# A change to a kernel

A Trainium2 kernel in raw Bass for eight cores. Each change is traced through the code before it is run; then its result is given, and at the end why.

## The inputs

From the reference program:

~~~python
kernel_name = 'mk_prb_d1_jaxref_1024_ab427d'
def setup_inputs(seed: int = 0):
    np.random.seed(seed)
    _w = jnp.asarray
    def _L0_attn_setup():
        import jax, jax.numpy as jnp
        import numpy as np
        import math
        D_MODEL = 1024
        EMB = 1024
        key = jax.random.key(seed)
        ks = jax.random.split(key, 9)
        s = 1.0 / math.sqrt(EMB)
        x = jax.random.normal(ks[0], (4, 2048, EMB), dtype=jnp.float32)
        W1 = jax.random.uniform(ks[1], (EMB, EMB), minval=-s, maxval=s)
        b1 = jax.random.uniform(ks[2], (EMB,), minval=-s, maxval=s)
        W2 = jax.random.uniform(ks[3], (EMB, EMB), minval=-s, maxval=s)
        b2 = jax.random.uniform(ks[4], (EMB,), minval=-s, maxval=s)
        W3 = jax.random.uniform(ks[5], (EMB, EMB), minval=-s, maxval=s)
        b3 = jax.random.uniform(ks[6], (EMB,), minval=-s, maxval=s)
        W4 = jax.random.uniform(ks[7], (EMB, EMB), minval=-s, maxval=s)
        b4 = jax.random.uniform(ks[8], (EMB,), minval=-s, maxval=s)
        return {'x': x, 'W1': W1, 'b1': b1, 'W2': W2, 'b2': b2, 'W3': W3, 'b3': b3, 'W4': W4, 'b4': b4}
    _L0_attn_in = _L0_attn_setup()
    def _L0_ffn_setup():
        import jax, jax.numpy as jnp
        import numpy as np
        OUT_FEATURES = 512
        IN_FEATURES = 512
        def _unfold_tt(G1, G2):
            W = jnp.einsum('abcd,cefg->abefdg', G1, G2)
            return W.reshape(OUT_FEATURES, IN_FEATURES)
        key = jax.random.key(seed)
        ks = jax.random.split(key, 5)
        std = np.sqrt(2.0 / IN_FEATURES).astype(np.float32)
        x = jax.random.normal(ks[0], (8, 4096, 2 * IN_FEATURES), dtype=jnp.float32)
        G1_R = jax.random.uniform(ks[1], (1, 32, 4, 32), jnp.float32, -std, std)
        G2_R = jax.random.uniform(ks[2], (4, 16, 1, 16), jnp.float32, -std, std)
        G1_I = jax.random.uniform(ks[3], (1, 32, 4, 32), jnp.float32, -std, std)
        G2_I = jax.random.uniform(ks[4], (4, 16, 1, 16), jnp.float32, -std, std)
        bias_real = jnp.zeros((OUT_FEATURES,), jnp.float32)
        bias_imag = jnp.zeros((OUT_FEATURES,), jnp.float32)
        return {'x': x, 'G1_R': G1_R, 'G2_R': G2_R, 'G1_I': G1_I, 'G2_I': G2_I, 'bias_real': bias_real, 'bias_imag': bias_imag}
    _L0_ffn_in = _L0_ffn_setup()
    _d = {
        "L0_attn_x": _L0_attn_in["x"],
        "L0_attn_W1": _L0_attn_in["W1"],
        "L0_attn_b1": _L0_attn_in["b1"],
        "L0_attn_W2": _L0_attn_in["W2"],
        "L0_attn_b2": _L0_attn_in["b2"],
        "L0_attn_W3": _L0_attn_in["W3"],
        "L0_attn_b3": _L0_attn_in["b3"],
        "L0_attn_W4": _L0_attn_in["W4"],
        "L0_attn_b4": _L0_attn_in["b4"],
        "L0_ffn_G1_R": _L0_ffn_in["G1_R"],
        "L0_ffn_G2_R": _L0_ffn_in["G2_R"],
        "L0_ffn_G1_I": _L0_ffn_in["G1_I"],
        "L0_ffn_G2_I": _L0_ffn_in["G2_I"],
        "L0_ffn_bias_real": _L0_ffn_in["bias_real"],
        "L0_ffn_bias_imag": _L0_ffn_in["bias_imag"],
    }
    _x0 = _d["L0_attn_x"]
    _d["L0_attn_x"] = jax.random.normal(jax.random.fold_in(jax.random.key(seed), 1), (8, 4096, 1024), dtype=_x0.dtype)
    del _x0
    return _d
~~~

## The kernel

This version passes the check below. Parts that the changes do not touch are left out, as marked.

~~~python
import numpy as np
import concourse.bass as bass
import concourse.mybir as mybir
from concourse.bass_utils import run_bass_kernel_spmd
from contextlib import ExitStack
F32 = mybir.dt.float32
BF16 = mybir.dt.bfloat16
AF = mybir.ActivationFunctionType
ALU = mybir.AluOpType
AX = mybir.AxisListType
D = 1024
NCORES = 8
SCALE = 0.03125
T = 4096
# ... lines 15 to 21 stand in the diff
    x_d = nc.dram_tensor("x", [T, D], F32, kind="ExternalInput").ap()
    w1_d = nc.dram_tensor("W1", [D, D], F32, kind="ExternalInput").ap()
    b1_d = nc.dram_tensor("b1", [D], F32, kind="ExternalInput").ap()
    w2_d = nc.dram_tensor("W2", [D, D], F32, kind="ExternalInput").ap()
    b2_d = nc.dram_tensor("b2", [D], F32, kind="ExternalInput").ap()
    w3_d = nc.dram_tensor("W3", [D, D], F32, kind="ExternalInput").ap()
    b3_d = nc.dram_tensor("b3", [D], F32, kind="ExternalInput").ap()
    w4_d = nc.dram_tensor("W4", [D, D], F32, kind="ExternalInput").ap()
    b4_d = nc.dram_tensor("b4", [D], F32, kind="ExternalInput").ap()
    g1r_d = nc.dram_tensor("G1R", [1, 32, 4, 32], F32, kind="ExternalInput").ap()
    g2r_d = nc.dram_tensor("G2R", [4, 16, 1, 16], F32, kind="ExternalInput").ap()
    g1i_d = nc.dram_tensor("G1I", [1, 32, 4, 32], F32, kind="ExternalInput").ap()
    g2i_d = nc.dram_tensor("G2I", [4, 16, 1, 16], F32, kind="ExternalInput").ap()
# ... lines 35 to 41 stand in the diff
    V = E(nc.sbuf_tensor("V", [128, NT, D], BF16))
    A = E(nc.sbuf_tensor("A", [128, 8, D], BF16))
    Wf = E(nc.sbuf_tensor("Wf", [128, 4, 1536], BF16))
    S = E(nc.sbuf_tensor("S", [128, 2048], F32))
    Et = E(nc.sbuf_tensor("Et", [128, 4096], BF16))
    ET = E(nc.sbuf_tensor("ET", [128, 2, 32, 128], BF16))
    GT = E(nc.sbuf_tensor("GT", [128, 8, 512], BF16))
    xr = E(nc.sbuf_tensor("xr", [128, 2, D], F32))
    cb = E(nc.sbuf_tensor("cb", [128, D], F32))
# ... lines 51 to 57 stand in the diff
    rstd = E(nc.sbuf_tensor("rstd", [128, NT], F32))
    nmr = E(nc.sbuf_tensor("nmr", [128, NT], F32))
    c2 = E(nc.sbuf_tensor("c2", [128, NT], F32))
    mx8 = E(nc.sbuf_tensor("mx8", [128, 8], F32))
    mxv = E(nc.sbuf_tensor("mxv", [128, 1], F32))
    mxr = E(nc.sbuf_tensor("mxr", [128, 1], F32))
    rraw = E(nc.sbuf_tensor("rraw", [128, 1], F32))
    rrow = E(nc.sbuf_tensor("rrow", [128, 1], F32))
    ngm = E(nc.sbuf_tensor("ngm", [128, 1], F32))
    r8 = E(nc.sbuf_tensor("r8", [128, 2, 2], F32))
# ... lines 68 to 79 stand in the diff
    bn2 = XS[:, 1, 96:112].bitcast(F32).rearrange("p (s n) -> p s n", s=4)
    vep = XS[:, 1, 112:120].bitcast(F32).unsqueeze(2)
    sd1 = XS[:, 1, 120:128].bitcast(F32).unsqueeze(2)
# ... lines 83 to 94 stand in the diff
    ring = E(nc.psum_tensor("ring", [128, 2048], F32))
    po = E(nc.psum_tensor("po", [128, 1024], F32))
    pf = E(nc.psum_tensor("pf", [128, 1024], F32))
# ... lines 98 to 127 stand in the diff
    def sq_xn(k):
        return 8 + k if k < AFOLD + 2 else 24 + k
    def sq_w2(m):
        return AFOLD + 10 + m
    def sq_w1(m):
# ... lines 133 to 173 stand in the diff
        e.dma_start(xr[:, 1, :], x_d[rows(1), :]).then_inc(d_xr[1], 16)
        for i in range(NT):
            if i == 0:
                e.wait_ge(s_vmm, NT)
            elif i >= 2:
                e.wait_ge(s_pv, i - 1)
            for h in (1, 0):
                e.wait_ge(s_exp, 2 * i + 2 - h)
                e.dma_start_transpose(
                    ET[:, i % 2, 16 * h:16 * h + 16, :],
                    Et[:, 2048 * h:2048 * (h + 1)]).then_inc(d_t[h], 16)
            if i >= 1:
                o = i - 1
                e.wait_ge(s_cmb, o + 1)
                e.dma_start(out_d[rows(o), :], xr[:, o % 2, :]).then_inc(d_out[o % 2], 16)
                if i + 1 < NT:
                    e.wait_ge(d_out[o % 2], 16 * (o // 2 + 1))
                    e.dma_start(xr[:, o % 2, :], x_d[rows(i + 1), :]
                                ).then_inc(d_xr[o % 2], 16)
        o = NT - 1
        for h in range(2):
            e.wait_ge(s_cmb, NT + h)
            e.dma_start(out_d[rows(o), h * 512:(h + 1) * 512],
                        xr[:, o % 2, h * 512:(h + 1) * 512]).then_inc(d_out[o % 2], 16)
        e.wait_ge(d_out[0], 16 * (NT // 2))
        e.wait_ge(d_out[1], 16 * (NT // 2 + 1))
    def gpsimd_program(e):
        e.memset(ident[:, :], 0.0).then_inc(s_id, 1)
        e.wait_ge(s_id, 1)
# ... lines 203 to 231 stand in the diff
        e.tensor_tensor(Wf[:, :, 512:1024], Wf[:, :, 512:1024], Wf[:, :, 0:512],
                        ALU.subtract).then_inc(s_wsum, 1)
        e.wait_ge(s_cbe, 2)
        for i in range(NT):
            if i == 0:
                e.wait_ge(s_pt[0], sq_xn(NT - 2) // 2 + 1)
                e.wait_ge(s_pt[1], sq_xn(NT - 1) // 2 + 1)
            else:
                e.wait_ge(s_k1, i)
            e.tensor_tensor(XS[:, :, :], XT[:, 0:4, rows(i)], XT[:, 4:8, rows(i)],
                            ALU.add).then_inc(s_xs, 1)
            e.wait_ge(s_rraw, i + 1)
            e.tensor_tensor(xr[:, i % 2, :], xr[:, i % 2, :], cb[:, :],
                            ALU.add).then_inc(s_cba, 1)
    def vector_program(e):
        def stats(k):
            s = k % 4
            e.wait_ge(d_xg[k % 3], 16 * (k // 3 + 1))
            e.bn_stats(bn6[:, s, 0:6], xg[k % 3][:, 0:512]).then_inc(s_bns, 1)
            e.bn_stats(bn6[:, s, 6:12], xg[k % 3][:, 512:1024]).then_inc(s_bns, 1)
            e.wait_ge(s_bns, 2 * k + 2)
            e.bn_aggr(bn2[:, s, :], bn6[:, s, :]).then_inc(s_bna, 1)
            e.wait_ge(s_bna, k + 1)
            e.tensor_scalar_add(vep[:, s, :], bn2[:, s, 1:2], 1e-5).then_inc(s_vep, 1)
        def shift(k):
            e.wait_ge(s_rstd, k + 1)
            e.tensor_scalar(nmr[:, k:k + 1], bn2[:, k % 4, 0:1], rstd[:, k:k + 1], -1.0,
                            ALU.mult, ALU.mult).then_inc(s_nmr, 1)
        def evict_xn(k):
            e.wait_ge(s_xtp, k + 1)
            e.tensor_copy(XT[:, :, rows(k)], pt[0]).then_inc(s_pt[0], 1)
        def step(k):
            if k + 3 < NT:
                shift(k + 3)
            if k + 2 < NT and k % 2 == 0:
# ... lines 267 to 303 stand in the diff
            e.wait_ge(s_w2tp, m + 1)
            e.tensor_copy(W2T[:, :, rows(m)], pt[0]).then_inc(s_pt[0], 1)
        e.wait_ge(s_w1tp, 1)
        e.tensor_copy(wring[0], pt[0]).then_inc(s_pt[0], 1)
        e.wait_ge(s_cm, 1)
        e.tensor_copy(cc[:, :], bank[3][:, 0:9]).then_inc(s_c, 1)
        for m in (2, 4, 6):
            e.wait_ge(s_w1tp, m + 1)
            e.wait_ge(s_am, m - 1)
            e.tensor_copy(wring[0], pt[0]).then_inc(s_pt[0], 1)
        e.wait_ge(s_ubm, 8)
        e.tensor_copy(ub[:, :], ring[:, 1024:2048]).then_inc(s_ub, 1)
        e.wait_ge(s_ub, 1)
# ... lines 317 to 322 stand in the diff
                        ALU.mult, ALU.add).then_inc(s_c2, 1)
        def add_k12(i):
            s = i % 2
            e.wait_ge(s_cba, i + 1)
            e.wait_ge(s_k2, i + 1)
            e.tensor_add(xr[:, s, 512:1024], xr[:, s, 512:1024], pf[:, 512:1024]
                         ).then_inc(s_add2, 1)
            e.wait_ge(s_k1, i + 1)
            e.wait_ge(s_add2, i + 1)
            both = xr[:, s, :].rearrange("p (h n) -> p h n", h=2)
            e.tensor_add(both, both, pf[:, 0:512].unsqueeze(1).broadcast_to([128, 2, 512])
                         ).then_inc(s_add1, 1)
        def sub_k3(i):
            s = i % 2
            e.wait_ge(s_k3, i + 1)
            e.wait_ge(s_add1, i + 1)
            e.tensor_sub(xr[:, s, 0:512], xr[:, s, 0:512], pf[:, 512:1024]
                         ).then_inc(s_add3, 1)
        def combine(o):
            e.wait_ge(s_exp, 2 * o + 2)
            e.reduce_sum(rsm[:, :], r8[:, o % 2, :], axis=AX.X).then_inc(s_rs, 1)
            e.wait_ge(s_rs, o + 1)
            e.reciprocal(rrv[:, :], rsm[:, :]).then_inc(s_rr, 1)
            e.wait_ge(s_rr, o + 1)
            e.wait_ge(s_add3, o + 1)
        e.wait_ge(s_nsc, 1)
        e.wait_ge(s_c2, 1)
        for i in range(NT):
            for tb in range(NTB):
                e.wait_ge(s_smm, NTB * i + tb + 1)
                e.reduce_max(mx8[:, tb:tb + 1], bank[tb % 4], axis=AX.X).then_inc(s_smx, 1)
                if tb == (6 if i == 1 else 2) and i >= 1:
                    sub_k3(i - 1)
                if tb == 6:
                    e.wait_ge(d_xr[i % 2], 16 * (i // 2 + 1))
                    e.scalar_tensor_tensor(junk[:, :], xr[:, i % 2, :], 1.0, ub[:, :],
                                           ALU.mult, ALU.mult,
                                           accum_out=rraw[:, :]).then_inc(s_rraw, 1)
                    e.wait_ge(s_rraw, i + 1)
                    e.tensor_scalar(rrow[:, :], rraw[:, :], rstd[:, i:i + 1],
                                    c2[:, i:i + 1], ALU.mult, ALU.add).then_inc(s_rrow, 1)
            e.wait_ge(s_smx, NTB * (i + 1))
            e.reduce_max(mxv[:, :], mx8[:, :], axis=AX.X).then_inc(s_mxc, 1)
            e.wait_ge(s_mxc, i + 1)
            e.wait_ge(s_rrow, i + 1)
            e.tensor_add(mxr[:, :], mxv[:, :], rrow[:, :]).then_inc(s_mxr, 1)
            e.wait_ge(s_mxr, i + 1)
            if i >= 1:
                e.wait_ge(s_exp, 2 * i)
            e.scalar_tensor_tensor(ngm[:, :], mxr[:, :], rrow[:, 0:1], nsc[:, :],
                                   ALU.subtract, ALU.mult).then_inc(s_ngm, 1)
            add_k12(i)
            if i >= 1:
                o = i - 1
                combine(o)
                e.wait_ge(s_pv, o + 1)
                e.scalar_tensor_tensor(xr[:, o % 2, :], po[:, :], rrv[:, 0:1],
                                       xr[:, o % 2, :], ALU.mult, ALU.add).then_inc(s_cmb, 1)
        o = NT - 1
        sub_k3(o)
        combine(o)
        for h in range(2):
            hs = slice(h * 512, (h + 1) * 512)
            e.wait_ge(s_pvl, h + 1)
            e.scalar_tensor_tensor(xr[:, o % 2, hs], po[:, hs], rrv[:, 0:1],
                                   xr[:, o % 2, hs], ALU.mult, ALU.add).then_inc(s_cmb, 1)
    def scalar_program(e):
        def ln_rstd(k):
            e.wait_ge(s_vep, k + 1)
            e.activation(sd1[:, k % 4, :], vep[:, k % 4, :], AF.Ln).then_inc(s_ln, 1)
            e.wait_ge(s_ln, k + 1)
            e.activation(rstd[:, k:k + 1], sd1[:, k % 4, :], AF.Exp,
                         scale=-0.5).then_inc(s_rstd, 1)
        def evict_xn(k):
            e.wait_ge(s_xtp, k + 1)
            e.activation(XT[:, :, rows(k)], pt[1], AF.Identity).then_inc(s_pt[1], 1)
        def evict_v(k):
            e.wait_ge(s_vmm, k + 1)
            e.activation(V[:, k, :], big[(k + 1) % 2][:, :], AF.Identity).then_inc(s_vev, 1)
        def step(k):
            if k >= 1 and k != AFOLD:
                evict_v(k - 1)
            if k + 2 < NT and k % 2 == 1:
                evict_xn(k + 2)
            if k + 4 < NT:
                ln_rstd(k + 4)
        def evict_g(g):
            for c in range(8):
# ... lines 411 to 437 stand in the diff
            step(k)
        evict_v(AFOLD - 1)
        for m in (1, 3, 5, 7):
            e.wait_ge(s_w2tp, m + 1)
            e.activation(W2T[:, :, rows(m)], pt[1], AF.Identity).then_inc(s_pt[1], 1)
        for m in (1, 3, 5, 7):
            e.wait_ge(s_w1tp, m + 1)
            if m >= 2:
                e.wait_ge(s_am, m - 1)
            e.activation(wring[1], pt[1], AF.Identity).then_inc(s_pt[1], 1)
            for n in (m - 1, m):
                e.wait_ge(s_am, n + 1)
                e.activation(A[:, n, :], big[(n + 1) % 2][:, :], AF.Identity).then_inc(s_ae, 1)
        for k in range(AFOLD, NT - 1):
            step(k)
            if k == NT - 2:
                evict_g(0)
        evict_v(NT - 2)
        evict_v(NT - 1)
        for i in range(NT):
            for tb in range(4):
                e.wait_ge(s_smx, NTB * i + tb + 1)
                if i >= 1 and tb == 0:
                    e.wait_ge(s_exp, 2 * i)
                e.activation(S[:, tb * 512:(tb + 1) * 512], bank[tb],
                             AF.Identity).then_inc(s_scp, 1)
            e.wait_ge(s_ngm, i + 1)
            if i >= 1:
                e.wait_ge(d_t[1], 16 * i)
            e.activation(Et[:, 2048:4096], ring[:, :], AF.Exp, bias=ngm[:, 0:1],
                         scale=SCALE, accum_out=r8[:, i % 2, 1:2]).then_inc(s_exp, 1)
            if i >= 1:
                e.wait_ge(d_t[0], 16 * i)
            e.wait_ge(s_scp, 4 * i + 4)
            e.activation(Et[:, 0:2048], S[:, :], AF.Exp, bias=ngm[:, 0:1],
                         scale=SCALE, accum_out=r8[:, i % 2, 0:1]).then_inc(s_exp, 1)
            if i % 4 == 3 and i + 1 < NT:
                evict_g(i // 4 + 1)
    def tensor_program(e):
        def group(q, src, done, m):
            if q >= 2:
                e.wait_ge(s_pt[q % 2], q // 2)
            for j in range(8):
                tp = e.transpose(pt[q % 2][:, j, :], src(j), ident[:, :])
            tp.then_inc(done, 1)
        def w3_tps(m):
            e.wait_ge(d_w3[m // 2], 16)
            group(m, lambda j: W3raw[:, m, rows(j)], s_w3tp, m)
        def xn_tps(k):
            e.wait_ge(s_lnap, k + 1)
            group(sq_xn(k), lambda j: xnn[k % 2][:, rows(j)], s_xtp, k)
        def w2_tps(m):
            group(sq_w2(m), lambda j: W2raw[:, m, rows(j)], s_w2tp, m)
        def w1_tps(m):
            group(sq_w1(m), lambda j: W1raw[:, m, rows(j)], s_w1tp, m)
        def v_tile(k):
# ... lines 494 to 502 stand in the diff
                e.wait_ge(s_vev, k - 1)
            for h in range(2):
                for j in range(8):
                    mm = e.matmul(big[(k + 1) % 2][:, h * 512:(h + 1) * 512],
                                  XT[:, j, rows(k)], W34[:, j, h * 512:(h + 1) * 512],
                                  start=(j == 0), stop=(j == 7))
            mm.then_inc(s_vmm, 1)
        def g_group(g):
            for c in range(8):
                if c >= 4:
                    e.wait_ge(s_gev, 8 * g + c - 3)
                elif g >= 1:
                    e.wait_ge(s_exp, 2 * (4 * g - 1) + 1)
                elif c == 0:
                    e.wait_ge(s_ae, 8)
                    e.wait_ge(s_pt[0], sq_xn(NT - 2) // 2 + 1)
                    e.wait_ge(s_pt[1], sq_xn(NT - 1) // 2 + 1)
                    e.wait_ge(s_ub, 1)
                for k in range(8):
                    mm = e.matmul(bank[c % 4], A[:, k, rows(c)],
# ... lines 523 to 577 stand in the diff
            q = sq_w1(m)
            e.wait_ge(s_pt[q % 2], q // 2 + 1)
            if m == 4:
                e.wait_ge(s_c, 1)
            for j in range(8):
                mm = e.matmul(ring[:, 1024 + m * 128:1024 + (m + 1) * 128],
                              b2rep[:, j, :], wring[m % 2][:, j, :],
                              start=(j == 0), stop=(j == 7))
            mm.then_inc(s_ubm, 1)
            if m < 2:
                e.wait_ge(s_vev, AFOLD - 1 + m)
            else:
                e.wait_ge(s_ae, m - 1)
            for h in range(2):
                for j in range(8):
                    mm = e.matmul(big[(m + 1) % 2][:, h * 512:(h + 1) * 512],
                                  wring[m % 2][:, j, :], W2T[:, j, h * 512:(h + 1) * 512],
                                  start=(j == 0), stop=(j == 7))
            mm.then_inc(s_am, 1)
            if m + 2 < 8:
                w1_tps(m + 2)
        for k in range(AFOLD, NT):
            if k + 2 < NT:
                xn_tps(k + 2)
            if k == NT - 2:
                g_group(0)
            v_tile(k)
        def scores(i, blocks):
            for tb in blocks:
                if tb == 0 and i % 4 == 0:
                    e.wait_ge(s_gev, 8 * (i // 4) + 8)
                if tb >= 4:
                    e.wait_ge(s_scp, 4 * i + tb - 3)
                elif tb == 0 and i % 4 != 0:
                    e.wait_ge(s_exp, 2 * (i - 1) + 1)
                for c in range(8):
                    mm = e.matmul(bank[tb % 4], GT[:, c, rows(i % 4)],
                                  XT[:, c, tb * 512:(tb + 1) * 512],
                                  start=(c == 0), stop=(c == 7))
                mm.then_inc(s_smm, 1)
        def ffn12(i):
            if i == 0:
                e.wait_ge(s_wsum, 2)
                e.wait_ge(s_vev, NT - 1)
            else:
                e.wait_ge(s_add3, i)
            for c in range(4):
                mm = e.matmul(pf[:, 512:1024], XT[:, c, rows(i)], Wf[:, c, 512:1024],
                              start=(c == 0), stop=(c == 3))
            mm.then_inc(s_k2, 1)
            e.wait_ge(s_xs, i + 1)
            if i >= 1:
                e.wait_ge(s_add1, i)
            for c in range(4):
                mm = e.matmul(pf[:, 0:512], XS[:, c, :], Wf[:, c, 0:512],
                              start=(c == 0), stop=(c == 3))
            mm.then_inc(s_k1, 1)
        def ffn3(i):
            e.wait_ge(s_add2, i + 1)
            for c in range(4):
                mm = e.matmul(pf[:, 512:1024], XT[:, 4 + c, rows(i)], Wf[:, c, 1024:1536],
                              start=(c == 0), stop=(c == 3))
            mm.then_inc(s_k3, 1)
        def values(i, h):
            if h == 1:
                if i == 0:
                    e.wait_ge(s_vev, NT)
                else:
                    e.wait_ge(s_cmb, i)
            e.wait_ge(d_t[h], 16 * (i + 1))
            for tj in range(16 * h, 16 * h + 16):
                for v in range(2):
                    mm = e.matmul(po[:, v * 512:(v + 1) * 512], ET[:, i % 2, tj, :],
                                  V[:, tj, v * 512:(v + 1) * 512],
                                  start=(tj == 16), stop=(tj == 15))
            if h == 0:
                mm.then_inc(s_pv, 1)
        for i in range(NT):
            scores(i, range(4))
            if i == 1:
# ... lines 658 to 670 left out
        for h in range(2):
            for tj in range(32):
                mm = e.matmul(po[:, h * 512:(h + 1) * 512], ET[:, 1, tj, :],
                              V[:, tj, h * 512:(h + 1) * 512],
                              start=(tj == 0), stop=(tj == 31))
            mm.then_inc(s_pvl, 1)
# ... lines 677 to 706 left out
~~~

## The check

Each version is built for the chip and then run in the instruction-level simulator with its race detector on. The run must end, and the outputs must be finite and agree with the reference within bounds. A version can fail by a data race, a semaphore race, a deadlock, NaN or inf, wrong values, a read of memory that it has not written, or a refusal by the build. The simulator fills memory that was never written with NaN and refuses most reads of bytes that still belong to an earlier tile. The race detector takes semaphore waits and drains, with what follows from them, as order. Queue order serves between TensorE's matmuls and transposes, except in the row-tile case below; on another engine it does not order a compute instruction's write after an earlier compute instruction's read, whatever the distance. It also counts as data races, when nothing orders them, two engines on one PSUM bank and 32-partition quadrant, reads included; two matmuls from different row tiles of one tiling mode into one bank and quadrant; and two Pool instructions in which different Q7 cores both read or both write the same 16 partitions, the cores being counted from each operand's start partition. A wait on an engine's compute instruction covers its earlier compute instructions. Most reads of SBUF or PSUM bytes last written under another tensor's name are refused, padding included.

## Change 1, to the kernel above

~~~diff
--- before.py
+++ after.py
@@ -15,7 +15,7 @@
 NT = T // 128
 NTB = T // 512
 NGRP = NT // 4
-AFOLD = 8
+AFOLD = 16
 def build_nc():
     nc = bass.Bass("TRN2", target_bir_lowering=False,
                    dynamic_dma_scratch_size=8192)
@@ -35,7 +35,6 @@
     br_d = nc.dram_tensor("brl", [512], F32, kind="ExternalInput").ap()
     bi_d = nc.dram_tensor("bim", [512], F32, kind="ExternalInput").ap()
     out_d = nc.dram_tensor("out", [T, D], F32, kind="ExternalOutput").ap()
-    scr_d = [nc.dram_tensor(f"scr{ri}", [1024, 256], BF16).ap() for ri in range(2)]
     es = ExitStack()
     E = es.enter_context
     XT = E(nc.sbuf_tensor("XT", [128, 8, T], BF16))
@@ -51,7 +50,7 @@
     ub = E(nc.sbuf_tensor("ub", [128, D], F32))
     XS = E(nc.sbuf_tensor("XS", [128, 4, 128], BF16))
     junk = E(nc.sbuf_tensor("junk", [128, D], BF16))
-    bc = E(nc.sbuf_tensor("bc", [128, 3, 8], BF16))
+    b1c = E(nc.sbuf_tensor("b1c", [128, 8], BF16))
     cc = E(nc.sbuf_tensor("cc", [128, 9], F32))
     su = E(nc.sbuf_tensor("su", [128, 1], F32))
     nsc = E(nc.sbuf_tensor("nsc", [128, 1], F32))
@@ -68,12 +67,15 @@
     rsm = E(nc.sbuf_tensor("rsm", [128, 1], F32))
     rrv = E(nc.sbuf_tensor("rrv", [128, 1], F32))
     xg = [S[:, 0:1024], S[:, 1024:2048], xr[:, 0, :]]
-    bias_in = xr[:, 1, :]
+    b4_in = xr[:, 1, :]
+    bias_in = GT[:, 0:4, :].rearrange("p a n -> p (a n)").bitcast(F32)
     W3raw = V[:, 8:16, :]
     W4raw = V[:, 16:24, :]
     W2raw = V[:, 24:32, :]
     W2T = V[:, 16:24, :]
     W1raw = A
+    W3T = XT[:, :, 3072:4096]
+    W4half = [W4raw[:, :, 0:512], W4raw[:, :, 512:1024]]
     W34 = ET[:, :, :, :].rearrange("p a b c -> p (a b c)").rearrange("p (k n) -> p k n", k=8)
     ident = XS[:, 0, :]
     bn6 = XS[:, 1, 0:96].bitcast(F32).rearrange("p (s n) -> p s n", s=4)
@@ -83,12 +85,22 @@
     xnn = [Et[:, 0:1024], Et[:, 1024:2048]]
     wring = [Et[:, 2048:3072].rearrange("p (j n) -> p j n", j=8),
              Et[:, 3072:4096].rearrange("p (j n) -> p j n", j=8)]
-    kst = [GT[:, 4 * ri:4 * ri + 4, :].rearrange("p a n -> p (a n)")
-           .rearrange("p (q n) -> p q n", q=8) for ri in range(2)]
-    gflat = Wf[:, :, :].rearrange("p a n -> p (a n)")
-    g1p = gflat[0:4, 0:4096].bitcast(F32).rearrange("p (ri n) -> p ri n", ri=2)
-    g2n = gflat[0:4, 4096:5120].bitcast(F32).rearrange("p (ri n) -> p ri n", ri=2)
-    g2p = gflat[0:4, 5120:6144].bitcast(F32).rearrange("p (ri n) -> p ri n", ri=2)
+    aflat = A[:, :, :].rearrange("p a n -> p (a n)").bitcast(F32)
+    g1e = [aflat[:, 512 * ri:512 * (ri + 1)].rearrange("p (q d g) -> p q d g", q=4, d=8)
+           for ri in range(2)]
+    g2e = [aflat[0:64, 1024 + 128 * ri:1152 + 128 * ri].rearrange("p (d g) -> p d g", d=8)
+           for ri in range(2)]
+    g1x = [aflat[:, 1280 + 512 * ri:1792 + 512 * ri].rearrange("p (q b c) -> p q b c", q=4, b=32)
+           for ri in range(2)]
+    g2x = [aflat[:, 2304 + 64 * ri:2368 + 64 * ri].rearrange("p (c e) -> p c e", c=4)
+           for ri in range(2)]
+    identF = aflat[:, 2432:2560]
+    g1n = [aflat[:, 2560 + 32 * ri:2592 + 32 * ri] for ri in range(2)]
+    g2n = [aflat[0:64, 2624 + 16 * ri:2640 + 16 * ri] for ri in range(2)]
+    bn8 = aflat[0:24, 2656:2784]
+    wacc, wtmp = [[XT[:, 2 * u + v, 1024:3072].bitcast(F32)
+                   .rearrange("p (q b e) -> p q b e", q=2, b=32) for u in range(2)]
+                  for v in range(2)]
     rep = ub[:, :].bitcast(BF16).rearrange("p (s j n) -> p s j n", s=2, j=8)
     b2rep = rep[:, 0]
     b3rep = rep[:, 1]
@@ -98,30 +110,38 @@
     bank = [ring[:, 512 * b:512 * (b + 1)] for b in range(4)]
     pt = [bank[b].bitcast(BF16).rearrange("p (j n) -> p j n", j=8) for b in range(2)]
     big = [po, pf]
+    obank = [po[:, 0:512], po[:, 512:1024], pf[:, 0:512], pf[:, 512:1024]]
+    fold = ([(8, 0)] + [(m, 0) for m in range(4)] + [(8, 1)] + [(m, 1) for m in range(4)]
+            + [(m, h) for m in range(4, 8) for h in range(2)])
+    gps = [bank[2], bank[3]]
+    g2ps = [pf[:, 512:576], pf[:, 576:640]]
+    bps = pf[:, 640:664]
     def sem(name):
         return E(nc.semaphore(name))
-    s_kron, s_w3tp, s_w34m, s_cbm = sem("kron"), sem("w3tp"), sem("w34m"), sem("cbm")
+    s_gtp, s_w3tp, s_w34m = sem("gtp"), sem("w3tp"), sem("w34m")
     s_xtp, s_vmm, s_w2tp, s_w1tp = sem("xtp"), sem("vmm"), sem("w2tp"), sem("w1tp")
     s_cm, s_am, s_ubm = sem("cm"), sem("am"), sem("ubm")
     s_gmm, s_smm, s_pv, s_pvl = sem("gmm"), sem("smm"), sem("pv"), sem("pvl")
     s_k1, s_k2, s_k3 = sem("k1"), sem("k2"), sem("k3")
     s_pt = [sem("pt0"), sem("pt1")]
-    s_g2p, s_kev, s_rep, s_cbe = sem("g2p"), sem("kev"), sem("rep"), sem("cbe")
+    s_idf, s_g1e, s_rep, s_cbe = sem("idf"), sem("g1e"), sem("rep"), sem("cbe")
+    s_wdv = sem("wdv")
     s_bns, s_bna, s_vep, s_nmr = sem("bns"), sem("bna"), sem("vep"), sem("nmr")
     s_c, s_ub, s_su, s_c2 = sem("c"), sem("ub"), sem("su"), sem("c2")
     s_smx, s_mxc, s_rraw, s_rrow = sem("smx"), sem("mxc"), sem("rraw"), sem("rrow")
     s_mxr, s_ngm, s_rs = sem("mxr"), sem("ngm"), sem("rs")
     s_add1, s_add2, s_add3 = sem("add1"), sem("add2"), sem("add3")
     s_rr, s_cmb = sem("rr"), sem("cmb")
-    s_kea, s_ln, s_rstd, s_w34e = sem("kea"), sem("ln"), sem("rstd"), sem("w34e")
+    s_g2e, s_gx = sem("g2e"), sem("gx")
+    s_ln, s_rstd, s_w34e = sem("ln"), sem("rstd"), sem("w34e")
     s_vev, s_ae, s_gev, s_scp, s_exp = sem("vev"), sem("ae"), sem("gev"), sem("scp"), sem("exp")
     s_id, s_nsc, s_lnap, s_wsum, s_cba = sem("id"), sem("nsc"), sem("lnap"), sem("wsum"), sem("cba")
-    s_xs = sem("xs")
+    s_xs, s_wpl = sem("xs"), sem("wpl")
     d_g, d_bb, d_bc = sem("d_g"), sem("d_bb"), sem("d_bc")
-    d_w4, d_w2, d_w1 = sem("d_w4"), sem("d_w2"), sem("d_w1")
+    d_w2, d_w1 = sem("d_w2"), sem("d_w1")
+    d_w4 = [sem("d_w4a"), sem("d_w4b")]
     d_w3 = [sem(f"d_w3{k}") for k in range(4)]
     d_xg = [sem(f"d_xg{k}") for k in range(3)]
-    d_scw, d_wf = sem("d_scw"), sem("d_wf")
     d_xr = [sem("d_xr0"), sem("d_xr1")]
     d_t = [sem("d_t0"), sem("d_t1")]
     d_out = [sem("d_out0"), sem("d_out1")]
@@ -133,41 +153,45 @@
         return AFOLD + 18 + m
     def rows(k):
         return slice(k * 128, (k + 1) * 128)
+    def weight_products(e, u, ri, qp, done, n):
+        ws = [128, 2, 32, 16]
+        qs = slice(2 * qp, 2 * qp + 2)
+        dst = (Wf[:, qs, 512 * ri:512 * (ri + 1)]
+               .rearrange("p q (b e) -> p q b e", b=32))
+        def product(out, c):
+            e.tensor_tensor(out, g1x[ri][:, qs, :, c].unsqueeze(3).broadcast_to(ws),
+                            g2x[ri][:, c, :].unsqueeze(1).unsqueeze(1).broadcast_to(ws),
+                            ALU.mult).then_inc(done, 1)
+        if n:
+            e.wait_ge(done, n)
+        product(wacc[u], 0)
+        for c in range(1, 4):
+            product(wtmp[u], c)
+            e.wait_ge(done, n + 2 * c)
+            e.tensor_tensor(wacc[u] if c < 3 else dst, wacc[u], wtmp[u], ALU.add
+                            ).then_inc(done, 1)
+            if c < 3:
+                e.wait_ge(done, n + 2 * c + 1)
     def sync_program(e):
-        e.dma_start(g1p[:, 0, :], bass.AP(
-            g1r_d.tensor, 0, [[32, 4], [128, 32], [1, 32]])).then_inc(d_g, 16)
-        e.dma_start(g1p[:, 1, :], bass.AP(
-            g1i_d.tensor, 0, [[32, 4], [128, 32], [1, 32]])).then_inc(d_g, 16)
-        e.dma_start(g2n[:, 0, :], bass.AP(
-            g2r_d.tensor, 0, [[256, 4], [1, 256]])).then_inc(d_g, 16)
-        e.dma_start(g2n[:, 1, :], bass.AP(
-            g2i_d.tensor, 0, [[256, 4], [1, 256]])).then_inc(d_g, 16)
+        for ri, (g1, g2) in enumerate(((g1r_d, g2r_d), (g1i_d, g2i_d))):
+            e.dma_start(g1n[ri], bass.AP(g1.tensor, 0, [[32, 128], [1, 32]])).then_inc(d_g, 16)
+            e.dma_start(g2n[ri], bass.AP(g2.tensor, 0, [[16, 64], [1, 16]])).then_inc(d_g, 16)
+        for s, b_d in enumerate((b1_d, b2_d, b3_d)):
+            e.dma_start(bn8[8 * s:8 * s + 8, :], bass.AP(b_d.tensor, 0, [[128, 8], [1, 128]])
+                        ).then_inc(d_bc, 16)
+        e.wait_ge(d_w3[2], 16)
         for k in range(3):
             e.dma_start(xg[k], x_d[rows(k), :]).then_inc(d_xg[k], 16)
-        e.dma_start(cb[:, :], bass.AP(b4_d.tensor, 0, [[0, 128], [1, 1024]])
-                    ).then_inc(d_bb, 16)
-        e.dma_start(bias_in[:, 0:512], bass.AP(br_d.tensor, 0, [[0, 128], [1, 512]])
-                    ).then_inc(d_bb, 16)
-        e.dma_start(bias_in[:, 512:1024], bass.AP(bi_d.tensor, 0, [[0, 128], [1, 512]])
-                    ).then_inc(d_bb, 16)
-        for ri in range(2):
-            e.wait_ge(s_kev, 4 * ri + 4)
-            e.wait_ge(s_kea, 4 * ri + 4)
-            e.dma_start(scr_d[ri].rearrange("(q p) n -> p q n", p=128),
-                        kst[ri]).then_inc(d_scw, 16)
         for k in range(3, NT):
             e.wait_ge(s_lnap, k - 2)
             e.dma_start(xg[k % 3], x_d[rows(k), :]).then_inc(d_xg[k % 3], 16)
-            if k >= 12 and k % 2 == 0 and k < 28:
-                ri, q = divmod((k - 12) // 2, 4)
-                if k == 12:
-                    e.wait_ge(d_scw, 32)
-                    e.wait_ge(s_kron, 16)
-                e.dma_start(
-                    Wf[:, q, ri * 512:(ri + 1) * 512]
-                    .rearrange("p (b e) -> p b e", b=32),
-                    bass.AP(scr_d[ri].tensor, q * 2048, [[16, 128], [8192, 32], [1, 16]])
-                ).then_inc(d_wf, 16)
+            if k == 24:
+                e.dma_start(b4_in, bass.AP(b4_d.tensor, 0, [[0, 128], [1, 1024]])
+                            ).then_inc(d_bb, 16)
+                e.dma_start(bias_in[:, 0:512], bass.AP(br_d.tensor, 0, [[0, 128], [1, 512]])
+                            ).then_inc(d_bb, 16)
+                e.dma_start(bias_in[:, 512:1024], bass.AP(bi_d.tensor, 0, [[0, 128], [1, 512]])
+                            ).then_inc(d_bb, 16)
         e.wait_ge(s_lnap, NT)
         e.dma_start(xr[:, 0, :], x_d[rows(0), :]).then_inc(d_xr[0], 16)
         e.wait_ge(s_cbe, 2)
@@ -203,29 +227,41 @@
         e.affine_select(out=ident[:, :], in_=ident[:, :],
                         compare_op=ALU.not_equal, fill=1.0, base=0,
                         pattern=[[-1, 128]], channel_multiplier=1).then_inc(s_id, 1)
-        e.dma_start(W4raw, w4_d.rearrange("(c p) n -> p c n", p=128)).then_inc(d_w4, 16)
-        for k in range(4):
-            e.dma_start(W3raw[:, 2 * k:2 * k + 2, :],
-                        w3_d[256 * k:256 * (k + 1), :]
-                        .rearrange("(c p) n -> p c n", p=128)).then_inc(d_w3[k], 16)
-        for s, b_d in enumerate((b1_d, b2_d, b3_d)):
-            e.dma_start(bc[:, s, :], bass.AP(b_d.tensor, 0, [[1, 128], [128, 8]]),
-                        allow_slow_non_contiguous=True).then_inc(d_bc, 16)
+        def load_w4(h):
+            e.dma_start(W4half[h], w4_d[:, 512 * h:512 * (h + 1)]
+                        .rearrange("(c p) n -> p c n", p=128)).then_inc(d_w4[h], 16)
+        def load_pair(dst, src, k, done):
+            e.dma_start(dst[:, 2 * k:2 * k + 2, :],
+                        src[256 * k:256 * (k + 1), :]
+                        .rearrange("(c p) n -> p c n", p=128)).then_inc(done, 16)
+        load_w4(0)
+        load_pair(W3raw, w3_d, 0, d_w3[0])
+        load_pair(W3raw, w3_d, 1, d_w3[1])
+        load_w4(1)
+        load_pair(W3raw, w3_d, 2, d_w3[2])
+        load_pair(W3raw, w3_d, 3, d_w3[3])
+        load_pair(W2raw, w2_d, 0, d_w2)
+        load_pair(W2raw, w2_d, 1, d_w2)
         e.memset(nsc[:, :], -SCALE).then_inc(s_nsc, 1)
+        e.wait_ge(s_gx, 4)
+        weight_products(e, 1, 1, 1, s_wpl, 0)
         def ln_apply(k):
             e.wait_ge(s_nmr, k + 1)
             if k >= 2:
                 e.wait_ge(s_xtp, k - 1)
             e.tensor_scalar(xnn[k % 2], xg[k % 3], rstd[:, k:k + 1], nmr[:, k:k + 1],
                             ALU.mult, ALU.add).then_inc(s_lnap, 1)
-        ln_apply(0)
-        ln_apply(1)
-        e.dma_start(W2raw, w2_d.rearrange("(c p) n -> p c n", p=128)).then_inc(d_w2, 16)
-        e.dma_start(W1raw[:, :, :],
-                    w1_d.rearrange("(c p) n -> p c n", p=128)).then_inc(d_w1, 16)
-        for k in range(2, NT):
+        for k in range(NT):
             ln_apply(k)
-        e.wait_ge(d_wf, 128)
+            if k in (1, 3):
+                load_pair(W2raw, w2_d, 2 + k // 2, d_w2)
+            elif k in (5, 7, 9, 11):
+                if k == 5:
+                    e.wait_ge(s_wdv, 21)
+                    e.wait_ge(s_wpl, 7)
+                load_pair(W1raw, w1_d, (k - 5) // 2, d_w1)
+        e.wait_ge(s_wdv, 21)
+        e.wait_ge(s_wpl, 7)
         e.tensor_tensor(Wf[:, :, 1024:1536], Wf[:, :, 0:512], Wf[:, :, 512:1024],
                         ALU.add).then_inc(s_wsum, 1)
         e.wait_ge(s_wsum, 1)
@@ -267,37 +303,36 @@
                 evict_xn(k + 2)
             if k + 4 < NT:
                 stats(k + 4)
+        def evict_w3(m):
+            e.wait_ge(s_w3tp, m + 1)
+            e.tensor_copy(W3T[:, :, rows(m)], pt[0]).then_inc(s_pt[0], 1)
+        e.wait_ge(s_id, 2)
+        e.tensor_copy(identF, ident[:, :]).then_inc(s_idf, 1)
         e.wait_ge(d_g, 64)
-        e.tensor_copy(g2p[:, :, :].rearrange("p ri (g e) -> p ri g e", g=16),
-                      g2n[:, :, :].rearrange("p ri (e g) -> p ri g e", e=16)
-                      ).then_inc(s_g2p, 1)
-        for n in range(8):
-            ri, q = divmod(2 * n, 8)
-            e.wait_ge(s_kron, 2 * n + 1)
-            e.tensor_copy(kst[ri][:, q, :], bank[2][:, 0:256]).then_inc(s_kev, 1)
+        for ri in range(2):
+            e.tensor_copy(g1e[ri], g1n[ri].rearrange("p (q d) -> p q d", q=4)
+                          .unsqueeze(3).broadcast_to([128, 4, 8, 16])).then_inc(s_g1e, 1)
+        e.wait_ge(s_gtp, 3)
+        e.tensor_copy(b1c[:, :], bps[:, 0:8]).then_inc(s_rep, 1)
+        for s in range(2):
+            e.tensor_copy(rep[:, s], bps[:, 8 * s + 8:8 * s + 16].unsqueeze(2)
+                          .broadcast_to([128, 8, 128])).then_inc(s_rep, 1)
+        e.wait_ge(s_gx, 4)
+        weight_products(e, 0, 0, 0, s_wdv, 0)
+        evict_w3(0)
+        evict_w3(2)
+        weight_products(e, 0, 0, 1, s_wdv, 7)
+        evict_w3(4)
+        evict_w3(6)
         stats(0)
         stats(1)
+        shift(0)
         stats(2)
-        shift(0)
         shift(1)
-        for m in (0, 2, 4, 6):
-            e.wait_ge(s_w3tp, m + 1)
-            if m >= 2:
-                e.wait_ge(s_w34m, m - 1)
-            e.tensor_copy(wring[0], pt[0]).then_inc(s_pt[0], 1)
-        e.wait_ge(d_bc, 48)
-        e.tensor_copy(b2rep, bc[:, 1, :].unsqueeze(2).broadcast_to([128, 8, 128])
-                      ).then_inc(s_rep, 1)
-        e.tensor_copy(b3rep, bc[:, 2, :].unsqueeze(2).broadcast_to([128, 8, 128])
-                      ).then_inc(s_rep, 1)
+        evict_xn(0)
+        shift(2)
         stats(3)
-        shift(2)
-        evict_xn(0)
-        e.wait_ge(d_bb, 48)
-        e.wait_ge(s_cbm, 1)
-        e.tensor_add(cb[:, :], cb[:, :], po[:, :]).then_inc(s_cbe, 1)
-        e.wait_ge(s_cbe, 1)
-        e.tensor_add(cb[:, :], cb[:, :], bias_in).then_inc(s_cbe, 1)
+        weight_products(e, 0, 1, 0, s_wdv, 14)
         for k in range(AFOLD):
             step(k)
         for m in (0, 2, 4, 6):
@@ -317,6 +352,11 @@
         e.reduce_sum(su[:, :], ub[:, :], axis=AX.X).then_inc(s_su, 1)
         for k in range(AFOLD, NT):
             step(k)
+        e.wait_ge(d_bb, 48)
+        e.wait_ge(s_w34e, 6)
+        e.tensor_add(cb[:, :], cb[:, :], b4_in).then_inc(s_cbe, 1)
+        e.wait_ge(s_cbe, 1)
+        e.tensor_add(cb[:, :], cb[:, :], bias_in).then_inc(s_cbe, 1)
         e.wait_ge(s_su, 1)
         e.wait_ge(s_nmr, NT)
         e.tensor_scalar(c2[:, :], nmr[:, :], su[:, 0:1], cc[:, 8:9],
@@ -411,27 +451,48 @@
                 e.wait_ge(s_gmm, 8 * g + c + 1)
                 if c == 0:
                     if g == 0:
-                        e.wait_ge(d_scw, 32)
+                        e.wait_ge(s_cbe, 2)
                         e.wait_ge(s_c, 1)
                     else:
                         e.wait_ge(s_smm, NTB * 4 * g)
                 e.activation(GT[:, c, :], bank[c % 4], AF.Identity,
                              bias=cc[:, c:c + 1]).then_inc(s_gev, 1)
-        for n in range(8):
-            ri, q = divmod(2 * n + 1, 8)
-            e.wait_ge(s_kron, 2 * n + 2)
-            e.activation(kst[ri][:, q, :], bank[3][:, 0:256], AF.Identity).then_inc(s_kea, 1)
+        def evict_w3(m):
+            e.wait_ge(s_w3tp, m + 1)
+            e.activation(W3T[:, :, rows(m)], pt[1], AF.Identity).then_inc(s_pt[1], 1)
+        def evict_w34(n0, n1):
+            for n in range(n0, n1):
+                m, h = fold[n]
+                hs = slice(512 * h, 512 * (h + 1))
+                e.wait_ge(s_w34m, n + 1)
+                e.activation(W34[:, m, hs] if m < 8 else cb[:, hs], obank[n % 4],
+                             AF.Identity).then_inc(s_w34e, 1)
+        e.wait_ge(d_g, 64)
+        for ri in range(2):
+            e.activation(g2e[ri], g2n[ri].unsqueeze(1).broadcast_to([64, 8, 16]),
+                         AF.Identity).then_inc(s_g2e, 1)
+        for ri in range(2):
+            e.wait_ge(s_gtp, ri + 1)
+            e.activation(g1x[ri].rearrange("p q b c -> p (q b c)"), gps[ri], AF.Identity
+                         ).then_inc(s_gx, 1)
+        e.wait_ge(s_gtp, 3)
+        for ri in range(2):
+            e.activation(g2x[ri].rearrange("p c e -> p (c e)"), g2ps[ri], AF.Identity
+                         ).then_inc(s_gx, 1)
+        evict_w34(0, 1)
+        evict_w3(1)
+        evict_w34(1, 3)
+        evict_w3(3)
+        evict_w34(3, 8)
+        evict_w3(5)
+        evict_w34(8, 12)
+        evict_w3(7)
+        evict_w34(12, 14)
         ln_rstd(0)
+        evict_w34(14, 16)
         ln_rstd(1)
+        evict_w34(16, 18)
         ln_rstd(2)
-        for m in (1, 3, 5, 7):
-            e.wait_ge(s_w3tp, m + 1)
-            if m >= 2:
-                e.wait_ge(s_w34m, m - 1)
-            e.activation(wring[1], pt[1], AF.Identity).then_inc(s_pt[1], 1)
-            for n in (m - 1, m):
-                e.wait_ge(s_w34m, n + 1)
-                e.activation(W34[:, n, :], big[n % 2][:, :], AF.Identity).then_inc(s_w34e, 1)
         ln_rstd(3)
         evict_xn(1)
         for k in range(AFOLD):
@@ -494,9 +555,7 @@
             q = sq_xn(k)
             e.wait_ge(s_pt[q % 2], q // 2 + 1)
             if k == 0:
-                e.wait_ge(s_w34e, 8)
-            elif k == 1:
-                e.wait_ge(s_cbe, 1)
+                e.wait_ge(s_w34e, 18)
             elif k in (AFOLD, AFOLD + 1):
                 e.wait_ge(s_ae, k - AFOLD + 7)
             else:
@@ -523,55 +582,67 @@
                                   XT[:, k, g * 512:(g + 1) * 512],
                                   start=(k == 0), stop=(k == 7))
                 mm.then_inc(s_gmm, 1)
-        e.wait_ge(d_g, 64)
-        e.wait_ge(s_g2p, 1)
-        for n in range(16):
-            ri, q = divmod(n, 8)
-            if n >= 2:
-                e.wait_ge((s_kev, s_kea)[n % 2], n // 2)
-            e.matmul(bank[2 + n % 2][:, 0:256], g1p[:, ri, rows(q)], g2p[:, ri, :],
-                     start=True, stop=True).then_inc(s_kron, 1)
-        e.wait_ge(s_id, 2)
+        e.wait_ge(s_idf, 1)
+        for ri in range(2):
+            e.wait_ge(s_g1e, ri + 1)
+            for q in range(4):
+                mm = e.matmul(gps[ri][:, rows(q)],
+                              g1e[ri][:, q].rearrange("p d g -> p (d g)"), identF,
+                              start=True, stop=True)
+            mm.then_inc(s_gtp, 1)
+        e.wait_ge(s_g2e, 2)
+        for ri in range(2):
+            e.matmul(g2ps[ri], g2e[ri].rearrange("p d g -> p (d g)"), identF[0:64, 0:64],
+                     start=True, stop=True)
+        e.wait_ge(d_bc, 48)
+        e.matmul(bps, bn8, identF[0:24, 0:24], start=True, stop=True).then_inc(s_gtp, 1)
+        def fold34(n0, n1):
+            for n in range(n0, n1):
+                m, h = fold[n]
+                e.wait_ge(d_w4[h], 16)
+                if m < 8:
+                    e.wait_ge(s_pt[m % 2], m // 2 + 1)
+                else:
+                    e.wait_ge(s_rep, 3)
+                if n == 3:
+                    e.wait_ge(s_gx, 4)
+                elif n >= 4:
+                    e.wait_ge(s_w34e, n - 3)
+                for j in range(8):
+                    mm = e.matmul(obank[n % 4],
+                                  W3T[:, j, rows(m)] if m < 8 else b3rep[:, j, :],
+                                  W4half[h][:, j, :], start=(j == 0), stop=(j == 7))
+                mm.then_inc(s_w34m, 1)
+        fold34(0, 1)
         w3_tps(0)
         w3_tps(1)
-        e.wait_ge(d_w4, 16)
-        for m in range(8):
-            e.wait_ge(s_pt[m % 2], m // 2 + 1)
-            if m >= 2:
-                e.wait_ge(s_w34e, m - 1)
-            for h in range(2):
-                for j in range(8):
-                    mm = e.matmul(big[m % 2][:, h * 512:(h + 1) * 512],
-                                  wring[m % 2][:, j, :], W4raw[:, j, h * 512:(h + 1) * 512],
-                                  start=(j == 0), stop=(j == 7))
-            mm.then_inc(s_w34m, 1)
-            if m + 2 < 8:
-                w3_tps(m + 2)
+        fold34(1, 3)
+        w3_tps(2)
+        w3_tps(3)
+        fold34(3, 8)
+        w3_tps(4)
+        w3_tps(5)
+        fold34(8, 12)
+        w3_tps(6)
+        w3_tps(7)
+        fold34(12, 18)
         xn_tps(0)
         xn_tps(1)
-        e.wait_ge(s_rep, 2)
-        e.wait_ge(s_w34e, 7)
-        for h in range(2):
-            for j in range(8):
-                mm = e.matmul(po[:, h * 512:(h + 1) * 512], b3rep[:, j, :],
-                              W4raw[:, j, h * 512:(h + 1) * 512],
-                              start=(j == 0), stop=(j == 7))
-        mm.then_inc(s_cbm, 1)
         for k in range(AFOLD):
             xn_tps(k + 2)
             v_tile(k)
-        e.wait_ge(d_w2, 16)
+        e.wait_ge(d_w2, 64)
         for m in range(8):
             w2_tps(m)
-        e.wait_ge(d_w1, 16)
+        e.wait_ge(d_w1, 64)
         w1_tps(0)
         w1_tps(1)
         for m in range(8):
             for j in range(8):
-                e.matmul(bank[3][:, m:m + 1], W2T[:, j, rows(m)], bc[:, 0, j:j + 1],
+                e.matmul(bank[3][:, m:m + 1], W2T[:, j, rows(m)], b1c[:, j:j + 1],
                          start=(j == 0), stop=(j == 7))
         for j in range(8):
-            mm = e.matmul(bank[3][:, 8:9], b2rep[:, j, :], bc[:, 0, j:j + 1],
+            mm = e.matmul(bank[3][:, 8:9], b2rep[:, j, :], b1c[:, j:j + 1],
                           start=(j == 0), stop=(j == 7))
         mm.then_inc(s_cm, 1)
         for m in range(8):
~~~

### Trace

1. The diff in order.
- `AFOLD` goes from 8 to 16. The DRAM scratch `scr_d` goes. `bc` becomes `b1c`.
- Views: `b4_in` (xr slot 1), `bias_in` (GT 0:4), `W3T` (XT columns 3072:4096), `W4half`, the fp32 views of A (`g1e`, `g2e`, `g1x`, `g2x`, `identF`, `g1n`, `g2n`, `bn8`), and `wacc`/`wtmp` in XT columns 1024:3072.
- PSUM: `obank` (four halves of po/pf), `gps` (ring banks 2, 3), `g2ps` and `bps` in pf 512:664.
- Semaphores: `s_gtp`, `s_idf`, `s_g1e`, `s_g2e`, `s_gx`, `s_wdv`, `s_wpl`, and a list `d_w4`.
- `weight_products` is new; sync loads are rewritten, W1/W2 loads are split into pairs, and W3W4 is folded in 18 half tiles.
- The biases are added to `cb` late; `v_tile` loses its k==1 wait.

2. A layout. fp32 offsets: g1e 0..1024, g2e ..1280, g1x ..2304, g2x ..2432, identF ..2560, g1n ..2624, g2n ..2656, bn8 ..2784, of 4096. They are disjoint. W1 overwrites A only after `s_wdv` 21 and `s_wpl` 7 at k == 5. Those follow `s_gx` 4, and DVE has also waited for `s_gtp` 3. All readers are covered.

3. Are the weight values right? G1 flat is b*128+c*32+d, so `g1n` has row (b c) and column d. The product with the identity gives out[(d g),(b c)], and `g1x` is split as q, b, c. `g2n` has row (c e), column g, and gives out[(d g),(c e)]. The product over b, e summed over c matches 'abcd,cefg->abefdg' with in = d*16+g and out = b*16+e. The bias columns 0:8, 8:16, 16:24 are b1, b2, b3, matching `b1c`, `b2rep`, `b3rep`.

4. `weight_products` counts: 1 + 3*2 = 7 increments. For n = 7: first product 8, c=1 product 9, wait 9, sum 10, wait 10, c=2 product 11, wait 11, sum 12, wait 12, c=3 product 13, wait 13, sum 14. DVE ends at 21, Pool at 7. Each tensor has three free dims (2, 32, 16), and Pool touches SBUF only.

5. Does a later XT write hit `wacc`? `evict_xn(8)` waits for `s_xtp` 9, which follows `s_lnap` 9, then `s_nmr` 9, a DVE increment after the last product. Pool's products precede `ln_apply(0)`. Columns 3072:4096 are rewritten from tile 24 on, after all fold matmuls, through `s_xtp`. Both are ordered.

6. Fold trips. n=0 is (8,0) on obank 0, waiting for `s_rep` 3. n=3 is (2,0) on obank 3 and waits for `s_gx` 4. n=4 waits for `s_w34e` 1, and n=17, which is (7,1), waits for 14. Transposes m=4 need `s_pt[0]` 2, and m=7 needs `s_pt[1]` 3. ACT interleaves evict_w3(1), 1..2, evict_w3(3), 3..7, evict_w3(5), 8..11, evict_w3(7), so no cycle appears. The DVE shifts need `s_rstd` 1 and 2, which come after half tiles 13 and 15; PE needs only `s_w34e` 12 for n=15. This closes.

7. Numbering with AFOLD 16: xn 8..25, W2 26..33, W1 34..41, xn from 42. No gap. A tiles m=0, 1 wait for `s_vev` 15, 16, matching the users of pf (k=14) and po (k=15). `v_tile` 16 and 17 wait for `s_ae` 7 and 8. `v_tile(1)` now waits for `s_vev` 0, which is void, but `v_tile(0)` waited for `s_w34e` 18, and that covers po.

8. `cb` is written by ACT at n=0 and n=5; the add waits for `s_w34e` 6. `bias_in` in GT is read before `evict_g(0)`, which waits for `s_cbe` 2. xr slot 1 is reloaded after `s_cbe` 2. This closes.

9. PSUM sharing at the start. Banks 2 and 3: PE fills bank 2, `s_gtp` 1, ACT reads it while PE fills bank 3, `s_gtp` 2. Only ACT reads either one. Closed.

10. The pf bank. pf is 1024 fp32, two banks; columns 512:1024 are its second bank. `g2ps = [pf[:, 512:576], pf[:, 576:640]]` and `bps = pf[:, 640:664]` both lie there, on all 128 partitions. PE writes all three and raises `s_gtp` to 3 on the last. Writes against reads are ordered.

Who reads? ACT: `e.wait_ge(s_gtp, 3)`, then two activations out of `g2ps[ri]`, raising `s_gx` to 3 and 4. DVE: `e.wait_ge(s_gtp, 3)`, then `tensor_copy(b1c[:, :], bps[:, 0:8])` and two copies of `bps` into `rep`, raising `s_rep`.

11. Does a wait order these two readers? DVE waits for `s_gx` 4 only after its three copies. ACT never waits for `s_rep` or any other DVE increment between its `s_gtp` 3 wait and its `g2ps` reads; its next waits are in `evict_w34(0, 1)`, afterwards. The last common predecessor is PE's last setup matmul, so both engines are released by the same increment and read one bank, four shared quadrants. The Trainium skill, in its PSUM page, states that a ScalarE read with a VectorE read on one bank and quadrant raises a collision even at disjoint columns. The check counts this as a data race, reads included.

12. Remaining: obank 3 reuse at n=3 waits for `s_gx` 4, and `s_rep` 3 was waited for at n=0. Row tiles of the K=64 and K=24 matmuls both start at partition 0. No further fault is found.

13. Forecast: the counts, values and buffer reuse close, but the ACT reads of `g2ps` and DVE reads of `bps` in pf's second bank are unordered on every schedule, early in the run. The race detector should report a PSUM bank conflict there.

Verdict before the run: it fails with a data race (chance of passing: 5 in 100).

### Result

The version failed with a data race.

~~~text
PsumBankConflict: PSUM bank conflict (core 0): DVE READ(pf) and the earlier Activation READ(pf) both use PSUM bank 7, partitions 0-31, and nothing orders them: the earlier instruction is Activation instruction #5 and engine DVE is only synchronized with Activation instructions through #2.
Prior Instruction I-9593 : ACT Activation out=[dt.float32@A_set+2304:[[4096, 128], [1, 64]]] in=[dt.float32@pf_set+512:[[1024, 128], [1, 64]], 0, 1, 0] func=ActivationFunctionType.Identity  update:S[gx]++1
Current Instruction I-683 : DVE TensorCopy out=[dt.bfloat16@b1c_set:[[8, 128], [1, 8]]] in=[dt.float32@pf_set+640:[[1024, 128], [1, 8]]]  update:S[rep]++1
~~~

## Trying a fix

Step 11 found this fault. The Activation read at pf_set+512 (update gx) is the `g2ps[0]` copy; the DVE read at pf_set+640 (update rep) is the `b1c` copy. Both use bank 7. DVE's `s_gx` 4 wait must precede its `bps` copies.

~~~diff
--- before.py
+++ after.py
@@ -314,4 +314,5 @@
                           .unsqueeze(3).broadcast_to([128, 4, 8, 16])).then_inc(s_g1e, 1)
         e.wait_ge(s_gtp, 3)
+        e.wait_ge(s_gx, 4)
         e.tensor_copy(b1c[:, :], bps[:, 0:8]).then_inc(s_rep, 1)
         for s in range(2):
~~~

`s_gx` 4 marks the end of both `g2ps` reads, so all three `bps` reads now follow them. ACT reaches that count with only `d_g`, `s_gtp` 3 and its own work, none of which needs `s_rep`, so no cycle forms. PE's half tile n=0 still gets `s_rep` 3. No count or space changes. The remaining risk is a second fault in this large change that the early stop hid. Chance of passing: 86 in 100.

The patched version passed the check.

The run confirms that ordering the readers of pf's second bank is enough for the check, and that the added wait closes no cycle; the patched version was not run on a chip. The patch cures the fault and keeps the whole change. It gives up the overlap of DVE's three `bps` copies with ACT's setup reads, and leaves DVE's later `e.wait_ge(s_gx, 4)` redundant. ACT could instead wait for `s_rep` 3 before its `g2ps` reads.

## Why change 1 failed

The deciding rule is one bank and one 32-partition quadrant, two engines, reads included. It stands in the check, and the Trainium skill's PSUM page has it as measured: overlapping ScalarE and VectorE reads end with error 1004 and wrong data, so on a chip they would do harm; not run here. Before the change DVE and ACT evicted the setup products from separate banks, 2 and 3, and the biases came into `bc` by DMA, so no bank of setup products had two readers at that stage.

The trace in hindsight. The forecast was right, and by the real cause; steps 10 and 11 decided it. Recounted: `bps` spans 640 to 664 of pf, `g2x` starts at 2304 of A, `weight_products` gives 7 increments, and DVE ends at 21. The pass of the patched version, which differs by one added wait, supports step 3's weight layout, step 6's finding of no cycle and the reuse of obank 3 in step 12.

To carry over. When a change packs several small matmul outputs into one PSUM bank, list every engine that reads or writes any column of it, quadrant by quadrant, and check that a wait orders any two engines that share a 32-partition quadrant against each other, not only after the matmul.
